# A change to a kernel

A Trainium2 kernel in raw Bass. Each change is traced through the code before it is run; then its result is given, and at the end why.

## The inputs

From the reference program:

~~~python
kernel_name = 'mk_xattn_seq_d1_seqx_r4_2f29ba'
~~~

The reference program's inputs, by name, type and shape:

~~~text
x: float32 [8, 256, 512]
ctx_2048: float32 [8, 256, 512]
L0_xattn_ln1_w: float32 [512]
L0_xattn_ln1_b: float32 [512]
L0_xattn_ln2_w: float32 [512]
L0_xattn_ln2_b: float32 [512]
L0_xattn_maa_x: float32 [512]
L0_xattn_maa_w1: float32 [512, 160]
L0_xattn_maa_w2: float32 [5, 32, 512]
L0_xattn_maa_stack: float32 [5, 512]
L0_xattn_time_decay: float32 [512]
L0_xattn_decay_w1: float32 [512, 64]
L0_xattn_decay_w2: float32 [64, 512]
L0_xattn_faaaa: float32 [32, 16]
L0_xattn_Wr: float32 [512, 512]
L0_xattn_Wk: float32 [512, 512]
L0_xattn_Wv: float32 [512, 512]
L0_xattn_Wg: float32 [512, 512]
L0_xattn_Wo: float32 [512, 512]
L0_xattn_gn_w: float32 [512]
L0_xattn_gn_b: float32 [512]
L0_xattn_ffn_maa_k: float32 [512]
L0_xattn_ffn_maa_r: float32 [512]
L0_xattn_ffn_Wk: float32 [512, 512]
L0_xattn_ffn_Wr: float32 [512, 512]
L0_xattn_ffn_Wv: float32 [512, 512]
~~~

## The kernel

This version passes the check below. Parts that the changes do not touch are left out, as marked.

~~~python
from contextlib import ExitStack
import numpy as np
import concourse.bass as bass
from concourse import mybir
ALU = mybir.AluOpType
ACT = mybir.ActivationFunctionType
AX = mybir.AxisListType
F32 = mybir.dt.float32
B, L, E, H = 8, 256, 512, 32
S = E // H
P = 128
C = E // P
T = L // P
HP = P // S
LORA, NMIX, DEC = 32, 5, 64
EPS = 1e-5
PAIRS = B // 2 - 1
(LN1_W, LN1_B, LN2_W, LN2_B, MAA_X, MAA_STACK, TIME_DECAY, FAAAA, GN_W, GN_B, FFN_MAA_K, FFN_MAA_R,
 PREV_ATT, PREV_FFN, NCOLS) = (0, 1, 2, 3, 4, 5, 10, 11, 12, 13, 14, 15, 16, 16 + B, 16 + 2 * B)
MIXES = (1, 0, 2, 3, 4)
DIRECT = ((0, 0, 4), (1, 0, 4), (2, 0, 4), (4, 0, 2), (4, 2, 2), (8, 0, 1), (8, 1, 1), (8, 2, 1), (8, 3, 1))
ND = len(DIRECT)
STATE = ((16, 0, 1), (16, 1, 1), (16, 2, 1), (16, 3, 1), (32, 0, 2), (32, 2, 2), (64, 0, 4), (128, 0, 4))
NS = len(STATE)
LEVELS = (16, 32, 64, 128)
SCHEDULE = (
    "f_stats", "b_direct0", "b_direct1", "f_norm", "b_direct2", "b_direct3", "f_lora", "b_direct4",
    "f_mix0", "b_direct5", "f_mix1", "f_dec1", "b_direct6", "f_dec2", "f_mix2", "b_direct7", "f_k", "b_direct8",
    "b_vtok", "b_ktok16", "b_kv0", "b_kv1", "b_apply0", "b_kv2", "b_apply1", "b_kv3", "b_apply2", "b_apply3",
    "f_mix3", "f_v",
    "b_ktok32", "b_kv4", "b_kv5", "b_apply4", "b_apply5", "b_ktok64", "f_mix4", "b_kv6", "b_apply6", "b_ktok128",
    "b_kv7", "b_apply7", "b_s0", "b_att", "f_r", "b_gn", "b_wo", "f_g", "b_norm2", "b_mix2", "b_ffn", "b_out",
)
def spread(ap, axis, n):
    shape = list(ap.shape)
    shape[axis] = n
    return ap.broadcast_to(shape)
def wkv_kernel(nc, x, cols, s0, w1, w2a, w2b, dw1, dw2, wk, wv, wr, wg, wo, fk, fr, fv, ident, headmask, tokmask, out):
    with ExitStack() as ctx:
        def sb(name, shape):
            return ctx.enter_context(nc.sbuf_tensor(name, shape, F32))
        def sem(name):
            return ctx.enter_context(nc.semaphore(name))
# ... lines 44 to 46 left out
        hm_s = sb("hm_s", [P, P])
        tm_s = sb("tm_s", [P, 7])
        u_s = sb("u_s", [P, C, P])
        w1_s = sb("w1_s", [P, C, NMIX * LORA])
        w2a_s = sb("w2a_s", [P, E])
        w2b_s = sb("w2b_s", [LORA, E])
        dw1_s = sb("dw1_s", [P, C, DEC])
        dw2_s = sb("dw2_s", [DEC, E])
        big = {n: sb(n + "_s", [P, C, E]) for n in ("wk", "wv", "wr", "wg", "wo", "fk", "fr", "fv")}
# ... lines 56 to 63 left out
        xhat = sb("xhat", [P, T, E])
        xnT = sb("xnT", [P, C, L + 1])
        sx = sb("sx", [P, C, L])
        xmix = sb("xmix", [P, 2, C, L])
        thA = sb("thA", [P, L])
        thB = sb("thB", [LORA, L])
        dech = sb("dech", [DEC, L])
        rT, kT, vT, wT, gT = (sb(n, [P, 2, C * L]) for n in ("rT", "kT", "vT", "wT", "gT"))
        pp = sb("pp", [P, 2, 1024])
        qs = sb("qs", [P, 512])
        acc = sb("acc", [P, C * L])
        tot = sb("tot", [P, 1024])
        vtok = sb("vtok", [P, T, E])
        kexp = sb("kexp", [P, 4, T, E])
        sring = pp
        s0bd = sb("s0bd", [P, C, HP, S])
        gsum = sb("gsum", [P, T * H])
        gvar = sb("gvar", [P, T * H])
        gve = sb("gve", [P, T * H])
        grs = sb("grs", [P, T * H])
        cen = sb("cen", [P, T, E])
        x1 = sb("x1", [P, T, E])
        qb = x1[:, :, :].rearrange("p t e -> p (t e)")
        st2 = sb("st2", [P, T, 6])
        mv2 = sb("mv2", [P, T, 2])
        ve2 = sb("ve2", [P, T])
        rs2 = sb("rs2", [P, T])
        xn2T = sb("xn2T", [P, C, L + 1])
        xhat2 = cen
        xk = kexp[:, 0, :, :].rearrange("p t e -> p (t e)").rearrange("p (c l) -> p c l", c=C)
        xr = kexp[:, 1, :, :].rearrange("p t e -> p (t e)").rearrange("p (c l) -> p c l", c=C)
# ... lines 95 to 98 left out
        sx2 = yb
        outt = kexp[:, 3, :, :]
        FA, FB, BA, BB = (ctx.enter_context(nc.psum_tensor(n, [P, 1024], F32)) for n in ("FA", "FB", "BA", "BB"))
# ... lines 102 to 116 left out
        s_ = {n: sem(n) for n in names}
        def blocks(ap, m):
            return ap.rearrange("p (n two m) -> p n two m", two=2, m=m)
        def totals(m):
            at = sum(C * L // q for q in (2, 4, 8, 16, 32, 64, 128) if q < m)
            return tot[:, at:at + C * L // m]
        def pslot(b, par, i):
            return pp[:, (i + par) % 2, :]
        block = ctx.enter_context(nc.Block())
        def walk(eng, steps):
            def run(front, back):
                for name in SCHEDULE:
                    which = front if name[0] == "f" else back
                    if name in steps and which is not None:
                        steps[name](*which)
            run((0, 0, 0), None)
            run((1, 1, 0), (0, 0, 0))
            with eng.Fori(0, PAIRS) as j:
                run((2 * j + 2, 0, j + 1), (2 * j + 1, 1, j))
                run((2 * j + 3, 1, j + 1), (2 * j + 2, 0, j + 1))
            run(None, (B - 1, 1, B // 2 - 1))
        def first(b):
            return isinstance(b, int) and b == 0
# ... lines 140 to 174 left out
        def _(pool):
# ... lines 176 to 182 left out
            def inverse_root(mv_ready, mv, ve, ve_ready, rs, rs_ready, b):
                pool.wait_ge(mv_ready, b + 1)
                nc.gpsimd.tensor_tensor(ve[:], mv, eps_s[:, 0:T], ALU.add).then_inc(ve_ready, 1)
                pool.wait_ge(ve_ready, b + 1)
                nc.gpsimd.tensor_tensor(rs[:], ve[:], half_s[:, 0:T], ALU.pow).then_inc(rs_ready, 1)
            def f_stats(b, par, n):
                inverse_root(s_["mv1_ready"], mv1[:, :, 1], ve1, s_["ve1_ready"], rs1, s_["rs1_ready"], b)
            def f_norm(b, par, n):
                pool.wait_ge(s_["xnT_ready"], b + 1)
                if not first(b):
                    pool.wait_ge(s_["mixm_ready"], NMIX * b)
                nc.gpsimd.tensor_tensor(sx[:], xnT[:, :, 0:L], xnT[:, :, 1:L + 1],
                                        ALU.subtract).then_inc(s_["sx_ready"], 1)
            def f_mix(j):
                def run(b, par, n):
                    pool.wait_ge(s_["mixm_ready"], NMIX * b + j + 1)
                    slot = xmix[:, (j + 1) % 2]
                    nc.gpsimd.tensor_tensor(slot, slot, xnT[:, :, 1:L + 1], ALU.add).then_inc(s_["mix_ready"], 1)
                return run
            def b_direct(i):
                m, c0, nc_ = DIRECT[i]
                def run(b, par, n):
                    r, k = rT[:, par, c0 * L:(c0 + nc_) * L], kT[:, par, c0 * L:(c0 + nc_) * L]
                    if m == 0:
                        pool.wait_ge(s_["r_ready"], b + 1)
                        pool.wait_ge(s_["k_ready"], b + 1)
                        if not first(b):
                            pool.wait_ge(s_["o_ready"], b)
                    elif m > 1 and c0 == 0:
                        pool.wait_ge(s_["step_ready"], 7 * b + {2: 1, 4: 2, 8: 3}[m])
                    if i >= 2:
                        pool.wait_ge(s_["score_ready"], ND * b + i - 1)
                    slot = pslot(b, par, i)
                    if m == 0:
                        ins = nc.gpsimd.tensor_tensor(slot, r, k, ALU.mult)
                    elif m == 1:
                        ins = nc.gpsimd.tensor_tensor(slot[:, 0:C * L // 2], blocks(r, 1)[:, :, 1, 0],
                                                      blocks(k, 1)[:, :, 0, 0], ALU.mult)
                    else:
                        ins = nc.gpsimd.tensor_tensor(
                            slot.rearrange("p (n i j) -> p n i j", i=m, j=m),
                            spread(blocks(r, m)[:, :, 1, :].unsqueeze(3), 3, m),
                            spread(blocks(k, m)[:, :, 0, :].unsqueeze(2), 2, m), ALU.mult)
                    ins.then_inc(s_["p_ready"], 1)
                return run
            def b_vtok(b, par, n):
                if not first(b):
                    pool.wait_ge(s_["o_ready"], b)
                nc.gpsimd.tensor_tensor(
# ... lines 232 to 242 left out
                                        ALU.mult).then_inc(s_["nrm_ready"], 1)
            def b_wo(b, par, n):
                inverse_root(s_["mv2_ready"], mv2[:, :, 1], ve2, s_["ve2_ready"], rs2, s_["rs2_ready"], b)
            def b_norm2(b, par, n):
                pool.wait_ge(s_["xn2T_ready"], b + 1)
                nc.gpsimd.tensor_tensor(sx2, xn2T[:, :, 0:L], xn2T[:, :, 1:L + 1],
                                        ALU.subtract).then_inc(s_["sx2_ready"], 1)
            steps = dict(f_stats=f_stats, f_norm=f_norm, b_vtok=b_vtok, b_gn=b_gn, b_wo=b_wo, b_norm2=b_norm2)
            steps.update({f"f_mix{j}": f_mix(j) for j in range(NMIX)})
            steps.update({f"b_direct{i}": b_direct(i) for i in range(ND)})
            walk(pool, steps)
        @block.tensor
        def _(pe):
# ... lines 256 to 267 left out
            def project(dst, weight, src):
                for c in range(C):
                    for q in range(C):
                        ins = nc.tensor.matmul(dst[:, c * L:(c + 1) * L], weight[:, q, c * P:(c + 1) * P],
                                               src[:, q, :], start=(q == 0), stop=(q == C - 1))
                return ins
# ... lines 274 to 288 left out
            def f_lora(b, par, n):
# ... lines 290 to 292 left out
                    pe.wait_ge(s_["g_ready"], b)
                    pe.wait_ge(s_["gate_ready"], b)
                for q in range(C):
                    nc.tensor.matmul(FB[:, 0:L], w1_s[:, q, 0:P], xmix[:, 0, q, :], start=(q == 0), stop=(q == C - 1))
                for q in range(C):
                    ins = nc.tensor.matmul(FB[0:LORA, 512:512 + L], w1_s[:, q, P:P + LORA], xmix[:, 0, q, :],
                                           start=(q == 0), stop=(q == C - 1))
                ins.then_inc(s_["lora_ready"], 1)
            def f_mix(j):
                i = MIXES[j]
                def run(b, par, n):
                    if j == 0:
                        loaded("w2", 32)
                        pe.wait_ge(s_["th_ready"], 2 * b + 2)
                    else:
                        pe.wait_ge(s_["mixm_ready"], NMIX * b + j)
                    for c in range(C):
                        if i < 4:
                            lhs, rhs = w2a_s[32 * i:32 * i + 32, c * P:(c + 1) * P], thA[32 * i:32 * i + 32, :]
                        else:
                            lhs, rhs = w2b_s[:, c * P:(c + 1) * P], thB[:, :]
                        ins = nc.tensor.matmul(FA[:, c * L:(c + 1) * L], lhs, rhs, start=True, stop=True)
                    ins.then_inc(s_["m2_ready"], 1)
                return run
            def f_dec1(b, par, n):
                loaded("dw", 32)
                pe.wait_ge(s_["mix_ready"], NMIX * b + 1)
                pe.wait_ge(s_["th_ready"], 2 * b + 2)
                for q in range(C):
                    ins = nc.tensor.matmul(FB[0:DEC, 0:L], dw1_s[:, q, :], xmix[:, 1, q, :],
                                           start=(q == 0), stop=(q == C - 1))
                ins.then_inc(s_["dec1_ready"], 1)
            def f_dec2(b, par, n):
# ... lines 326 to 330 left out
            def f_proj(read, j, weight, done):
                def run(b, par, n):
                    loaded(weight)
                    pe.wait_ge(s_["mix_ready"], NMIX * b + j + 1)
                    pe.wait_ge(s_[read], b + 1)
                    project(FB, big[weight], xmix[:, (j + 1) % 2]).then_inc(s_[done], 1)
                return run
            def b_direct(i):
                m, c0, nc_ = DIRECT[i]
                dst = BA if i % 2 == 0 else BB
                def run(b, par, n):
# ... lines 342 to 347 left out
                            pe.wait_ge(s_["relu_ready"], b)
                    else:
                        pe.wait_ge(s_["q_ready"], ND * b + i - 1)
                    slot = pslot(b, par, i)
                    if m == 0:
                        for c in range(C):
                            ins = nc.tensor.matmul(dst[:, c * L:(c + 1) * L], u_s[:, c, :], slot[:, c * L:(c + 1) * L],
# ... lines 355 to 365 left out
            def b_ktok(l):
                m = LEVELS[l]
                def run(b, par, n):
                    pe.wait_ge(s_["step_ready"], 7 * b + (4, 5, 6, 7)[l])
                    if l == 0:
                        pe.wait_ge(s_["vtok_ready"], b + 1)
                    else:
                        q = [i for i, st in enumerate(STATE) if st[0] == m][0]
                        pe.wait_ge(s_["s_ready"], NS * b + q)
                    src = kT[:, par, :]
                    if m < P:
                        ins = transpose_tokens(BA, src)
                    else:
                        for c in range(C):
                            ins = nc.tensor.transpose(BA[:, c * P:(c + 1) * P], src[:, c * L:c * L + P], ident_s[:])
                    ins.then_inc(s_["ktokT_ready"], 1)
                return run
            def pieces(q):
                m, c0, nc_ = STATE[q]
                nb = L // (2 * m)
                return [(j, c0 + j // nb, j % nb) for j in range(nc_ * nb)]
            def b_kv(q):
                m = STATE[q][0]
                def run(b, par, n):
                    pe.wait_ge(s_["ktok_ready"], 4 * b + LEVELS.index(m) + 1)
                    if q > 0 and STATE[q - 1][0] == m:
                        pe.wait_ge(s_["s_ready"], NS * b + q)
                    for j, c, i in pieces(q):
                        per = max(P // (2 * m), 1)
                        ins = nc.tensor.matmul(BA[:, j * P:(j + 1) * P], kexp[:, i % per, i // per, c * P:(c + 1) * P],
                                               vtok[:, i // per, c * P:(c + 1) * P], start=True, stop=True)
                    ins.then_inc(s_["kv_ready"], 1)
                return run
            def b_apply(q):
                m = STATE[q][0]
                def run(b, par, n):
                    if q == 0:
                        pe.wait_ge(s_["step_ready"], 7 * b + 4)
                    if q > 0 and STATE[q - 1][0] != m:
                        pe.wait_ge(s_["rstep_ready"], 4 * b + LEVELS.index(m))
                    pe.wait_ge(s_["s_ready"], NS * b + q + 1)
                    for j, c, i in pieces(q):
                        t0 = 2 * m * i + m
                        ins = nc.tensor.matmul(BB[:, c * L + t0:c * L + t0 + m], sring[:, q % 2, j * P:(j + 1) * P],
                                               rT[:, par, c * L + t0:c * L + t0 + m],
                                               start=(m == LEVELS[0] and c % 2 == 0 and i == 0), stop=False,
                                               skip_group_check=True)
                    ins.then_inc(s_["applied"], 1)
                return run
# ... lines 415 to 430 left out
            def b_wo(b, par, n):
                loaded("wo")
                pe.wait_ge(s_["y_ready"], b + 1)
                project_tokens(BA, big["wo"], yb).then_inc(s_["wo_ready"], 1)
            def b_norm2(b, par, n):
                pe.wait_ge(s_["xhat2_ready"], b + 1)
                transpose_channels(BA, xhat2).then_inc(s_["xhat2T_ready"], 1)
# ... lines 438 to 451 left out
                         f_r=f_proj("v_ready", 3, "wr", "projr_ready"), f_g=f_proj("r_ready", 4, "wg", "projg_ready"),
                         b_vtok=b_vtok, b_s0=b_s0, b_att=b_att, b_gn=b_gn, b_wo=b_wo, b_norm2=b_norm2,
                         b_ffn=b_ffn, b_out=b_out)
            steps.update({f"f_mix{j}": f_mix(j) for j in range(NMIX)})
            steps.update({f"b_direct{i}": b_direct(i) for i in range(ND)})
            steps.update({f"b_ktok{m}": b_ktok(l) for l, m in enumerate(LEVELS)})
            steps.update({f"b_kv{q}": b_kv(q) for q in range(NS)})
            steps.update({f"b_apply{q}": b_apply(q) for q in range(NS)})
            walk(pe, steps)
        @block.scalar
        def _(act):
# ... lines 463 to 495 left out
            def f_proj(done, dst, ready):
                def run(b, par, n):
                    act.wait_ge(s_[done], b + 1)
                    if not first(b):
                        act.wait_ge(s_["o_ready"], b - 1)
                    nc.scalar.copy(dst[:, par, :], FB[:]).then_inc(s_[ready], 1)
                return run
# ... lines 503 to 510 left out
            def b_ktok(l):
                m = LEVELS[l]
                def run(b, par, n):
                    act.wait_ge(s_["ktokT_ready"], 4 * b + l + 1)
                    if l == 0:
                        if not first(b):
                            act.wait_ge(s_["stored"], 16 * b)
                    else:
                        q = [i for i, st in enumerate(STATE) if st[0] == m][0]
                        act.wait_ge(s_["kv_ready"], NS * b + q)
                    if m < P:
                        at = {16: 0, 32: 4, 64: 6}[m]
                        for i in range(P // (2 * m)):
                            ins = nc.scalar.activation(kexp[:, i, :, :].rearrange("p t e -> p (t e)"), BA[:],
                                                       ACT.Copy, scale=tm_s[:, at + i:at + i + 1])
                    else:
                        ins = nc.scalar.copy(kexp[:, 0, 0, :], BA[:, 0:E])
                    ins.then_inc(s_["ktok_ready"], 1)
                return run
            def b_att(b, par, n):
# ... lines 531 to 540 left out
            def b_norm2(b, par, n):
                act.wait_ge(s_["xhat2T_ready"], b + 1)
                nc.scalar.activation(xn2T[:, :, 0:1], cols_s[:, :, bass.ds(PREV_FFN + b, 1)], ACT.Copy)
                for c in range(C):
                    ins = nc.scalar.activation(xn2T[:, c, 1:L + 1], BA[:, c * L:(c + 1) * L], ACT.Identity,
                                               bias=col(LN2_B)(c), scale=col(LN2_W)(c))
                ins.then_inc(s_["xn2T_ready"], 1)
# ... lines 548 to 563 left out
        def _(dve):
# ... lines 565 to 573 left out
            def norm(dst, src, mv, rs):
                for t in range(T):
                    ins = nc.vector.tensor_scalar(dst[:, t, :], src[:, t, :], mv[:, t, 0:1], rs[:, t:t + 1],
                                                  ALU.subtract, ALU.mult)
                return ins
# ... lines 579 to 583 left out
                if not first(b):
                    dve.wait_ge(s_["xhatT_ready"], b)
                norm(xhat, xt[:, par], mv1, rs1).then_inc(s_["xhat_ready"], 1)
            def f_lora(b, par, n):
                dve.wait_ge(s_["sx_ready"], b + 1)
                if not first(b):
                    dve.wait_ge(s_["projr_ready"], b)
                for c in range(C):
                    ins = nc.vector.scalar_tensor_tensor(out=xmix[:, 0, c, :], in0=sx[:, c, :],
                                                         scalar=cols_s[:, c, MAA_X:MAA_X + 1],
                                                         in1=xnT[:, c, 1:L + 1], op0=ALU.mult, op1=ALU.add)
                ins.then_inc(s_["xin_ready"], 1)
            slot_read = {1: ("lora_ready", 0), 2: ("dec1_ready", 0), 3: ("projk_ready", 0), 4: ("projv_ready", 0)}
            def f_mix(j):
                def run(b, par, n):
                    dve.wait_ge(s_["m2_ready"], NMIX * b + j + 1)
                    if j == 0:
                        if not first(b):
                            dve.wait_ge(s_["projg_ready"], b)
                    else:
                        dve.wait_ge(s_[slot_read[j][0]], b + 1)
                    for c in range(C):
                        at = MAA_STACK + MIXES[j]
                        ins = nc.vector.scalar_tensor_tensor(out=xmix[:, (j + 1) % 2, c, :],
                                                             in0=FA[:, c * L:(c + 1) * L],
                                                             scalar=cols_s[:, c, at:at + 1], in1=sx[:, c, :],
                                                             op0=ALU.add, op1=ALU.mult)
                    ins.then_inc(s_["mixm_ready"], 1)
                return run
# ... lines 613 to 616 left out
            def decay_keys(par, m):
                w = wT[:, par, :] if m == 1 else totals(m)
                k = blocks(kT[:, par, :], m)[:, :, 0, :]
                return nc.vector.tensor_tensor(k, k, spread(blocks(w, 1)[:, :, 1, :], 2, m), ALU.mult)
            def decay_receptances(par, m):
                w = wT[:, par, :] if m == 1 else totals(m)
                r = blocks(rT[:, par, :], m)[:, :, 1, :]
                return nc.vector.tensor_tensor(r, r, spread(blocks(w, 1)[:, :, 0, :], 2, m), ALU.mult)
            def decay_totals(par, m):
                w = wT[:, par, :] if m == 1 else totals(m)
                return nc.vector.tensor_tensor(totals(2 * m), blocks(w, 1)[:, :, 0, 0], blocks(w, 1)[:, :, 1, 0],
                                               ALU.mult)
            def b_direct(i):
                m, c0, nc_ = DIRECT[i]
                src = BA if i % 2 == 0 else BB
                cl = slice(c0 * L, (c0 + nc_) * L)
                def run(b, par, n):
# ... lines 634 to 639 left out
                        return
                    v = blocks(vT[:, par, cl], m)[:, :, 0, :]
                    a = blocks(acc[:, cl], m)[:, :, 1, :]
                    if m == 1:
                        dve.wait_ge(s_["w_ready"], b + 1)
                    dve.wait_ge(s_["p_ready"], ND * b + i + 1)
                    if c0 + nc_ == C:
                        if m > 1:
                            dve.wait_ge(s_["step_ready"], 7 * b + m.bit_length() - 1)
                        decay_totals(par, m)
                        decay_keys(par, m)
                        decay_receptances(par, m).then_inc(s_["step_ready"], 1)
                    dve.wait_ge(s_["score_ready"], ND * b + i + 1)
                    if m == 1:
                        nc.vector.tensor_tensor(qb[:, 0:512], src[:, 0:512], v.rearrange("p n m -> p (n m)"),
# ... lines 655 to 670 left out
            def b_ktok(l):
                m = LEVELS[l]
                def run(b, par, n):
                    if m == P:
                        return
                    dve.wait_ge(s_["step_ready"], 7 * b + 4 + l)
                    dve.wait_ge(s_["ktokT_ready"], 4 * b + l + 1)
                    decay_totals(par, m)
                    decay_keys(par, m).then_inc(s_["step_ready"], 1)
                return run
            def b_kv(q):
                m = STATE[q][0]
                width = 512 if m == P else 1024
                def run(b, par, n):
                    dve.wait_ge(s_["kv_ready"], NS * b + q + 1)
                    if q >= 2:
                        dve.wait_ge(s_["applied"], NS * b + q - 1)
                    nc.vector.tensor_tensor(sring[:, q % 2, 0:width].rearrange("p (n k) -> p n k", k=P),
                                            BA[:, 0:width].rearrange("p (n k) -> p n k", k=P),
                                            spread(hm_s[:, :].unsqueeze(1), 1, width // P),
                                            ALU.mult).then_inc(s_["s_ready"], 1)
                return run
            def b_apply(q):
                m = STATE[q][0]
                l = LEVELS.index(m)
                def run(b, par, n):
                    if q + 1 < NS and STATE[q + 1][0] == m:
                        return
                    dve.wait_ge(s_["applied"], NS * b + q + 1)
                    dve.wait_ge(s_["step_ready"], 7 * b + 4 + l)
                    if l:
                        dve.wait_ge(s_["rstep_ready"], 4 * b + l)
                    ins = decay_receptances(par, m)
                    ins.then_inc(s_["rstep_ready"], 1)
                return run
            def b_s0(b, par, n):
                dve.wait_ge(s_["o_ready"], b + 1)
# ... lines 708 to 726 left out
                                               op1=ALU.mult).then_inc(s_["y_ready"], 1)
            def b_wo(b, par, n):
                dve.wait_ge(s_["wo_ready"], b + 1)
                nc.vector.tensor_tensor(x1[:, :, :].rearrange("p t e -> p (t e)"), BA[:],
                                        xt[:, par].rearrange("p t e -> p (t e)"), ALU.add).then_inc(s_["x1_ready"], 1)
                dve.wait_ge(s_["x1_ready"], b + 1)
                stats(x1, st2, s_["st2_ready"], mv2, s_["mv2_ready"], b)
                dve.wait_ge(s_["rs2_ready"], b + 1)
                norm(xhat2, x1, mv2, rs2).then_inc(s_["xhat2_ready"], 1)
            def b_mix2(b, par, n):
                dve.wait_ge(s_["sx2_ready"], b + 1)
                for dst, at, ready in ((xr, FFN_MAA_R, "xr_ready"), (xk, FFN_MAA_K, "xk_ready")):
                    for c in range(C):
# ... lines 740 to 743 left out
            def b_out(b, par, n):
# ... lines 745 to 747 left out
                                               op1=ALU.mult).then_inc(s_["mul_ready"], 1)
                dve.wait_ge(s_["mul_ready"], b + 1)
                nc.vector.scalar_tensor_tensor(out=outt.rearrange("p t e -> p (t e)"), in0=rf, scalar=0.5,
                                               in1=x1[:, :, :].rearrange("p t e -> p (t e)"), op0=ALU.mult,
                                               op1=ALU.add).then_inc(s_["out_ready"], 1)
            dve.wait_ge(c_loaded, 16 * 5)
            steps = dict(f_stats=f_stats, f_norm=f_norm, f_lora=f_lora, f_g=f_g, b_s0=b_s0, b_att=b_att, b_gn=b_gn,
                         b_wo=b_wo, b_mix2=b_mix2, b_out=b_out)
            steps.update({f"f_mix{j}": f_mix(j) for j in range(NMIX)})
            steps.update({f"b_direct{i}": b_direct(i) for i in range(ND)})
            steps.update({f"b_ktok{m}": b_ktok(l) for l, m in enumerate(LEVELS)})
            steps.update({f"b_kv{q}": b_kv(q) for q in range(NS)})
            steps.update({f"b_apply{q}": b_apply(q) for q in range(NS)})
            walk(dve, steps)
def kernel(**inputs):
    import concourse.bacc as bacc
# ... lines 764 to 787 left out
    args = [nc.dram_tensor(k, v.shape, mybir.dt.from_np(v.dtype), kind="ExternalInput").ap()
            for k, v in arrays.items()]
    args.append(nc.dram_tensor("out", (B, L, E), F32, kind="ExternalOutput").ap())
# ... lines 791 to 794 left out
~~~

## The check

Each version is built for the chip and then run in the instruction-level simulator with its race detector on. The run must end, and the outputs must be finite and agree with the reference within bounds. A version can fail by a data race, a semaphore race, a deadlock, NaN or inf, wrong values, a read of memory that it has not written, or a refusal by the build. The simulator fills memory that was never written with NaN and refuses most reads of bytes that still belong to an earlier tile.

## Change 1, to the kernel above

~~~diff
--- before.py
+++ after.py
@@ -20,16 +20,24 @@
 MIXES = (1, 0, 2, 3, 4)
 DIRECT = ((0, 0, 4), (1, 0, 4), (2, 0, 4), (4, 0, 2), (4, 2, 2), (8, 0, 1), (8, 1, 1), (8, 2, 1), (8, 3, 1))
 ND = len(DIRECT)
-STATE = ((16, 0, 1), (16, 1, 1), (16, 2, 1), (16, 3, 1), (32, 0, 2), (32, 2, 2), (64, 0, 4), (128, 0, 4))
+LEVELS = (16, 32, 64, 128)
+STATE = tuple((m, tuple((c, i) for c in range(C) for i in range(L // (2 * m)))[4 * k:4 * k + 4])
+              for m in LEVELS for k in range(C * L // (8 * m)))
 NS = len(STATE)
-LEVELS = (16, 32, 64, 128)
+LEVEL_AT = {m: [p[0] for p in STATE].index(m) for m in LEVELS}
+KEYS_AT = {16: 0, 32: 0, 64: 2, 128: 3}
 SCHEDULE = (
-    "f_stats", "b_direct0", "b_direct1", "f_norm", "b_direct2", "b_direct3", "f_lora", "b_direct4",
-    "f_mix0", "b_direct5", "f_mix1", "f_dec1", "b_direct6", "f_dec2", "f_mix2", "b_direct7", "f_k", "b_direct8",
-    "b_vtok", "b_ktok16", "b_kv0", "b_kv1", "b_apply0", "b_kv2", "b_apply1", "b_kv3", "b_apply2", "b_apply3",
-    "f_mix3", "f_v",
-    "b_ktok32", "b_kv4", "b_kv5", "b_apply4", "b_apply5", "b_ktok64", "f_mix4", "b_kv6", "b_apply6", "b_ktok128",
-    "b_kv7", "b_apply7", "b_s0", "b_att", "f_r", "b_gn", "b_wo", "f_g", "b_norm2", "b_mix2", "b_ffn", "b_out",
+    "b_prod0", "b_prod1", "b_step1", "f_stats", "b_score0", "b_sum0", "f_norm", "b_prod2", "b_score1", "b_sum1",
+    "b_step2", "b_prod3", "b_prod4", "f_sx", "b_score2", "b_step4", "b_sum2", "f_xin", "b_prod5", "b_score3",
+    "b_sum3", "b_score4", "b_sum4", "b_prod6", "f_lora", "b_score5", "b_sum5", "b_prod7", "f_m20", "b_score6",
+    "f_mix0", "b_sum6", "f_add0", "b_prod8", "b_step8", "f_m21", "b_score7", "b_sum7", "f_dec1", "f_mix1", "f_add1",
+    "b_score8", "b_sum8", "b_s0bd",
+    "b_vtok", "b_ktok16", "f_m22", "f_mix2", "f_add2", "b_kv0", "b_kv1", "b_kv2", "b_apply0", "b_kv3", "b_apply1",
+    "b_kv4", "b_apply2", "b_kv5", "b_apply3", "b_kv6", "b_apply4", "b_kv7", "b_apply5", "b_apply6", "b_ktok32",
+    "b_apply7", "b_rstep16", "f_m23", "f_mix3", "f_add3", "b_kv8", "b_kv9", "b_kv10", "b_apply8", "b_kv11", "b_apply9",
+    "b_apply10", "b_ktok64", "b_apply11", "b_rstep32", "f_dec2", "b_kv12", "b_kv13", "b_apply12", "b_ktok128", "b_apply13", "b_rstep64",
+    "b_kv14", "b_apply14", "b_rstep128", "b_s0", "b_att", "f_k", "f_v", "b_gn", "f_m24", "f_mix4", "f_add4", "b_wo", "b_norm2",
+    "f_r", "b_ffn", "b_out", "f_g",
 )
 def spread(ap, axis, n):
     shape = list(ap.shape)
@@ -64,31 +72,31 @@
         xhat = sb("xhat", [P, T, E])
         xnT = sb("xnT", [P, C, L + 1])
         sx = sb("sx", [P, C, L])
-        xmix = sb("xmix", [P, 2, C, L])
+        xmix = sb("xmix", [P, 3, C, L])
         thA = sb("thA", [P, L])
         thB = sb("thB", [LORA, L])
         dech = sb("dech", [DEC, L])
         rT, kT, vT, wT, gT = (sb(n, [P, 2, C * L]) for n in ("rT", "kT", "vT", "wT", "gT"))
-        pp = sb("pp", [P, 2, 1024])
-        qs = sb("qs", [P, 512])
+        pp = sb("pp", [P, 3, 1024])
         acc = sb("acc", [P, C * L])
         tot = sb("tot", [P, 1024])
         vtok = sb("vtok", [P, T, E])
         kexp = sb("kexp", [P, 4, T, E])
-        sring = pp
+        sring = sb("sring", [P, 4, 512])
         s0bd = sb("s0bd", [P, C, HP, S])
         gsum = sb("gsum", [P, T * H])
         gvar = sb("gvar", [P, T * H])
         gve = sb("gve", [P, T * H])
         grs = sb("grs", [P, T * H])
-        cen = sb("cen", [P, T, E])
-        x1 = sb("x1", [P, T, E])
-        qb = x1[:, :, :].rearrange("p t e -> p (t e)")
+        cen = vtok
+        x1 = tot[:, :].rearrange("p (t e) -> p t e", t=T)
         st2 = sb("st2", [P, T, 6])
         mv2 = sb("mv2", [P, T, 2])
         ve2 = sb("ve2", [P, T])
         rs2 = sb("rs2", [P, T])
-        xn2T = sb("xn2T", [P, C, L + 1])
+        xn2T = sring[:, :, :].rearrange("p q k -> p (q k)")[:, 0:C * (L + 1)].rearrange("p (c l) -> p c l", c=C)
+        qb = kexp[:, 0, :, :].rearrange("p t e -> p (t e)")
+        qs = kexp[:, 1, 0, :]
         xhat2 = cen
         xk = kexp[:, 0, :, :].rearrange("p t e -> p (t e)").rearrange("p (c l) -> p c l", c=C)
         xr = kexp[:, 1, :, :].rearrange("p t e -> p (t e)").rearrange("p (c l) -> p c l", c=C)
@@ -120,8 +128,6 @@
         def totals(m):
             at = sum(C * L // q for q in (2, 4, 8, 16, 32, 64, 128) if q < m)
             return tot[:, at:at + C * L // m]
-        def pslot(b, par, i):
-            return pp[:, (i + par) % 2, :]
         block = ctx.enter_context(nc.Block())
         def walk(eng, steps):
             def run(front, back):
@@ -187,32 +193,30 @@
                 nc.gpsimd.tensor_tensor(rs[:], ve[:], half_s[:, 0:T], ALU.pow).then_inc(rs_ready, 1)
             def f_stats(b, par, n):
                 inverse_root(s_["mv1_ready"], mv1[:, :, 1], ve1, s_["ve1_ready"], rs1, s_["rs1_ready"], b)
-            def f_norm(b, par, n):
+            def f_sx(b, par, n):
                 pool.wait_ge(s_["xnT_ready"], b + 1)
                 if not first(b):
                     pool.wait_ge(s_["mixm_ready"], NMIX * b)
                 nc.gpsimd.tensor_tensor(sx[:], xnT[:, :, 0:L], xnT[:, :, 1:L + 1],
                                         ALU.subtract).then_inc(s_["sx_ready"], 1)
-            def f_mix(j):
+            def f_add(j):
                 def run(b, par, n):
                     pool.wait_ge(s_["mixm_ready"], NMIX * b + j + 1)
-                    slot = xmix[:, (j + 1) % 2]
+                    slot = xmix[:, j % 3]
                     nc.gpsimd.tensor_tensor(slot, slot, xnT[:, :, 1:L + 1], ALU.add).then_inc(s_["mix_ready"], 1)
                 return run
-            def b_direct(i):
+            def b_prod(i):
                 m, c0, nc_ = DIRECT[i]
                 def run(b, par, n):
                     r, k = rT[:, par, c0 * L:(c0 + nc_) * L], kT[:, par, c0 * L:(c0 + nc_) * L]
                     if m == 0:
                         pool.wait_ge(s_["r_ready"], b + 1)
                         pool.wait_ge(s_["k_ready"], b + 1)
-                        if not first(b):
-                            pool.wait_ge(s_["o_ready"], b)
                     elif m > 1 and c0 == 0:
                         pool.wait_ge(s_["step_ready"], 7 * b + {2: 1, 4: 2, 8: 3}[m])
-                    if i >= 2:
-                        pool.wait_ge(s_["score_ready"], ND * b + i - 1)
-                    slot = pslot(b, par, i)
+                    if i >= 3 or not first(b):
+                        pool.wait_ge(s_["score_ready"], ND * b + i - 2)
+                    slot = pp[:, i % 3, :]
                     if m == 0:
                         ins = nc.gpsimd.tensor_tensor(slot, r, k, ALU.mult)
                     elif m == 1:
@@ -225,7 +229,7 @@
                             spread(blocks(k, m)[:, :, 0, :].unsqueeze(2), 2, m), ALU.mult)
                     ins.then_inc(s_["p_ready"], 1)
                 return run
-            def b_vtok(b, par, n):
+            def b_s0bd(b, par, n):
                 if not first(b):
                     pool.wait_ge(s_["o_ready"], b)
                 nc.gpsimd.tensor_tensor(
@@ -243,13 +247,9 @@
                                         ALU.mult).then_inc(s_["nrm_ready"], 1)
             def b_wo(b, par, n):
                 inverse_root(s_["mv2_ready"], mv2[:, :, 1], ve2, s_["ve2_ready"], rs2, s_["rs2_ready"], b)
-            def b_norm2(b, par, n):
-                pool.wait_ge(s_["xn2T_ready"], b + 1)
-                nc.gpsimd.tensor_tensor(sx2, xn2T[:, :, 0:L], xn2T[:, :, 1:L + 1],
-                                        ALU.subtract).then_inc(s_["sx2_ready"], 1)
-            steps = dict(f_stats=f_stats, f_norm=f_norm, b_vtok=b_vtok, b_gn=b_gn, b_wo=b_wo, b_norm2=b_norm2)
-            steps.update({f"f_mix{j}": f_mix(j) for j in range(NMIX)})
-            steps.update({f"b_direct{i}": b_direct(i) for i in range(ND)})
+            steps = dict(f_stats=f_stats, f_sx=f_sx, b_s0bd=b_s0bd, b_gn=b_gn, b_wo=b_wo)
+            steps.update({f"f_add{j}": f_add(j) for j in range(NMIX)})
+            steps.update({f"b_prod{i}": b_prod(i) for i in range(ND)})
             walk(pool, steps)
         @block.tensor
         def _(pe):
@@ -293,12 +293,12 @@
                     pe.wait_ge(s_["g_ready"], b)
                     pe.wait_ge(s_["gate_ready"], b)
                 for q in range(C):
-                    nc.tensor.matmul(FB[:, 0:L], w1_s[:, q, 0:P], xmix[:, 0, q, :], start=(q == 0), stop=(q == C - 1))
+                    nc.tensor.matmul(FB[:, 0:L], w1_s[:, q, 0:P], xmix[:, 2, q, :], start=(q == 0), stop=(q == C - 1))
                 for q in range(C):
-                    ins = nc.tensor.matmul(FB[0:LORA, 512:512 + L], w1_s[:, q, P:P + LORA], xmix[:, 0, q, :],
+                    ins = nc.tensor.matmul(FB[0:LORA, 512:512 + L], w1_s[:, q, P:P + LORA], xmix[:, 2, q, :],
                                            start=(q == 0), stop=(q == C - 1))
                 ins.then_inc(s_["lora_ready"], 1)
-            def f_mix(j):
+            def f_m2(j):
                 i = MIXES[j]
                 def run(b, par, n):
                     if j == 0:
@@ -319,7 +319,7 @@
                 pe.wait_ge(s_["mix_ready"], NMIX * b + 1)
                 pe.wait_ge(s_["th_ready"], 2 * b + 2)
                 for q in range(C):
-                    ins = nc.tensor.matmul(FB[0:DEC, 0:L], dw1_s[:, q, :], xmix[:, 1, q, :],
+                    ins = nc.tensor.matmul(FB[0:DEC, 0:L], dw1_s[:, q, :], xmix[:, 0, q, :],
                                            start=(q == 0), stop=(q == C - 1))
                 ins.then_inc(s_["dec1_ready"], 1)
             def f_dec2(b, par, n):
@@ -333,9 +333,9 @@
                     loaded(weight)
                     pe.wait_ge(s_["mix_ready"], NMIX * b + j + 1)
                     pe.wait_ge(s_[read], b + 1)
-                    project(FB, big[weight], xmix[:, (j + 1) % 2]).then_inc(s_[done], 1)
-                return run
-            def b_direct(i):
+                    project(FB, big[weight], xmix[:, j % 3]).then_inc(s_[done], 1)
+                return run
+            def b_score(i):
                 m, c0, nc_ = DIRECT[i]
                 dst = BA if i % 2 == 0 else BB
                 def run(b, par, n):
@@ -348,7 +348,7 @@
                             pe.wait_ge(s_["relu_ready"], b)
                     else:
                         pe.wait_ge(s_["q_ready"], ND * b + i - 1)
-                    slot = pslot(b, par, i)
+                    slot = pp[:, i % 3, :]
                     if m == 0:
                         for c in range(C):
                             ins = nc.tensor.matmul(dst[:, c * L:(c + 1) * L], u_s[:, c, :], slot[:, c * L:(c + 1) * L],
@@ -370,8 +370,7 @@
                     if l == 0:
                         pe.wait_ge(s_["vtok_ready"], b + 1)
                     else:
-                        q = [i for i, st in enumerate(STATE) if st[0] == m][0]
-                        pe.wait_ge(s_["s_ready"], NS * b + q)
+                        pe.wait_ge(s_["s_ready"], NS * b + LEVEL_AT[m])
                     src = kT[:, par, :]
                     if m < P:
                         ins = transpose_tokens(BA, src)
@@ -380,33 +379,30 @@
                             ins = nc.tensor.transpose(BA[:, c * P:(c + 1) * P], src[:, c * L:c * L + P], ident_s[:])
                     ins.then_inc(s_["ktokT_ready"], 1)
                 return run
-            def pieces(q):
-                m, c0, nc_ = STATE[q]
-                nb = L // (2 * m)
-                return [(j, c0 + j // nb, j % nb) for j in range(nc_ * nb)]
             def b_kv(q):
-                m = STATE[q][0]
+                m, pairs = STATE[q]
+                bank, per = BA[:, q % 2 * 512:], max(P // (2 * m), 1)
                 def run(b, par, n):
                     pe.wait_ge(s_["ktok_ready"], 4 * b + LEVELS.index(m) + 1)
-                    if q > 0 and STATE[q - 1][0] == m:
-                        pe.wait_ge(s_["s_ready"], NS * b + q)
-                    for j, c, i in pieces(q):
-                        per = max(P // (2 * m), 1)
-                        ins = nc.tensor.matmul(BA[:, j * P:(j + 1) * P], kexp[:, i % per, i // per, c * P:(c + 1) * P],
+                    if q >= LEVEL_AT[m] + 2:
+                        pe.wait_ge(s_["s_ready"], NS * b + q - 1)
+                    for j, (c, i) in enumerate(pairs):
+                        ins = nc.tensor.matmul(bank[:, j * P:(j + 1) * P],
+                                               kexp[:, KEYS_AT[m] + i % per, i // per, c * P:(c + 1) * P],
                                                vtok[:, i // per, c * P:(c + 1) * P], start=True, stop=True)
                     ins.then_inc(s_["kv_ready"], 1)
                 return run
             def b_apply(q):
-                m = STATE[q][0]
+                m, pairs = STATE[q]
                 def run(b, par, n):
                     if q == 0:
                         pe.wait_ge(s_["step_ready"], 7 * b + 4)
-                    if q > 0 and STATE[q - 1][0] != m:
+                    elif q == LEVEL_AT[m]:
                         pe.wait_ge(s_["rstep_ready"], 4 * b + LEVELS.index(m))
                     pe.wait_ge(s_["s_ready"], NS * b + q + 1)
-                    for j, c, i in pieces(q):
+                    for j, (c, i) in enumerate(pairs):
                         t0 = 2 * m * i + m
-                        ins = nc.tensor.matmul(BB[:, c * L + t0:c * L + t0 + m], sring[:, q % 2, j * P:(j + 1) * P],
+                        ins = nc.tensor.matmul(BB[:, c * L + t0:c * L + t0 + m], sring[:, q % 4, j * P:(j + 1) * P],
                                                rT[:, par, c * L + t0:c * L + t0 + m],
                                                start=(m == LEVELS[0] and c % 2 == 0 and i == 0), stop=False,
                                                skip_group_check=True)
@@ -452,8 +448,8 @@
                          f_r=f_proj("v_ready", 3, "wr", "projr_ready"), f_g=f_proj("r_ready", 4, "wg", "projg_ready"),
                          b_vtok=b_vtok, b_s0=b_s0, b_att=b_att, b_gn=b_gn, b_wo=b_wo, b_norm2=b_norm2,
                          b_ffn=b_ffn, b_out=b_out)
-            steps.update({f"f_mix{j}": f_mix(j) for j in range(NMIX)})
-            steps.update({f"b_direct{i}": b_direct(i) for i in range(ND)})
+            steps.update({f"f_m2{j}": f_m2(j) for j in range(NMIX)})
+            steps.update({f"b_score{i}": b_score(i) for i in range(ND)})
             steps.update({f"b_ktok{m}": b_ktok(l) for l, m in enumerate(LEVELS)})
             steps.update({f"b_kv{q}": b_kv(q) for q in range(NS)})
             steps.update({f"b_apply{q}": b_apply(q) for q in range(NS)})
@@ -515,16 +511,16 @@
                     if l == 0:
                         if not first(b):
                             act.wait_ge(s_["stored"], 16 * b)
-                    else:
-                        q = [i for i, st in enumerate(STATE) if st[0] == m][0]
-                        act.wait_ge(s_["kv_ready"], NS * b + q)
+                        act.wait_ge(s_["acc_ready"], (ND - 1) * (b + 1))
+                    else:
+                        act.wait_ge(s_["kv_ready"], NS * b + LEVEL_AT[LEVELS[1]])
                     if m < P:
                         at = {16: 0, 32: 4, 64: 6}[m]
                         for i in range(P // (2 * m)):
-                            ins = nc.scalar.activation(kexp[:, i, :, :].rearrange("p t e -> p (t e)"), BA[:],
+                            ins = nc.scalar.activation(kexp[:, KEYS_AT[m] + i, :, :].rearrange("p t e -> p (t e)"), BA[:],
                                                        ACT.Copy, scale=tm_s[:, at + i:at + i + 1])
                     else:
-                        ins = nc.scalar.copy(kexp[:, 0, 0, :], BA[:, 0:E])
+                        ins = nc.scalar.copy(kexp[:, KEYS_AT[m], 0, :], BA[:, 0:E])
                     ins.then_inc(s_["ktok_ready"], 1)
                 return run
             def b_att(b, par, n):
@@ -584,27 +580,25 @@
                 if not first(b):
                     dve.wait_ge(s_["xhatT_ready"], b)
                 norm(xhat, xt[:, par], mv1, rs1).then_inc(s_["xhat_ready"], 1)
-            def f_lora(b, par, n):
+            def f_xin(b, par, n):
                 dve.wait_ge(s_["sx_ready"], b + 1)
                 if not first(b):
-                    dve.wait_ge(s_["projr_ready"], b)
-                for c in range(C):
-                    ins = nc.vector.scalar_tensor_tensor(out=xmix[:, 0, c, :], in0=sx[:, c, :],
+                    dve.wait_ge(s_["projv_ready"], b)
+                for c in range(C):
+                    ins = nc.vector.scalar_tensor_tensor(out=xmix[:, 2, c, :], in0=sx[:, c, :],
                                                          scalar=cols_s[:, c, MAA_X:MAA_X + 1],
                                                          in1=xnT[:, c, 1:L + 1], op0=ALU.mult, op1=ALU.add)
                 ins.then_inc(s_["xin_ready"], 1)
-            slot_read = {1: ("lora_ready", 0), 2: ("dec1_ready", 0), 3: ("projk_ready", 0), 4: ("projv_ready", 0)}
+            slot_read = (("projr_ready", 1), ("projg_ready", 1), ("lora_ready", 0), ("dec1_ready", 0), ("projk_ready", 0))
             def f_mix(j):
                 def run(b, par, n):
                     dve.wait_ge(s_["m2_ready"], NMIX * b + j + 1)
-                    if j == 0:
-                        if not first(b):
-                            dve.wait_ge(s_["projg_ready"], b)
-                    else:
-                        dve.wait_ge(s_[slot_read[j][0]], b + 1)
+                    used, behind = slot_read[j]
+                    if not (first(b) and behind):
+                        dve.wait_ge(s_[used], b + 1 - behind)
                     for c in range(C):
                         at = MAA_STACK + MIXES[j]
-                        ins = nc.vector.scalar_tensor_tensor(out=xmix[:, (j + 1) % 2, c, :],
+                        ins = nc.vector.scalar_tensor_tensor(out=xmix[:, j % 3, c, :],
                                                              in0=FA[:, c * L:(c + 1) * L],
                                                              scalar=cols_s[:, c, at:at + 1], in1=sx[:, c, :],
                                                              op0=ALU.add, op1=ALU.mult)
@@ -626,7 +620,21 @@
                 w = wT[:, par, :] if m == 1 else totals(m)
                 return nc.vector.tensor_tensor(totals(2 * m), blocks(w, 1)[:, :, 0, 0], blocks(w, 1)[:, :, 1, 0],
                                                ALU.mult)
-            def b_direct(i):
+            def b_step(m):
+                last = max(i for i, piece in enumerate(DIRECT) if piece[0] == m)
+                def run(b, par, n):
+                    dve.wait_ge(s_["p_ready"], ND * b + last + 1)
+                    if m == 1:
+                        dve.wait_ge(s_["w_ready"], b + 1)
+                        if not first(b):
+                            dve.wait_ge(s_["out_ready"], b)
+                    else:
+                        dve.wait_ge(s_["step_ready"], 7 * b + m.bit_length() - 1)
+                    decay_totals(par, m)
+                    decay_keys(par, m)
+                    decay_receptances(par, m).then_inc(s_["step_ready"], 1)
+                return run
+            def b_sum(i):
                 m, c0, nc_ = DIRECT[i]
                 src = BA if i % 2 == 0 else BB
                 cl = slice(c0 * L, (c0 + nc_) * L)
@@ -640,15 +648,6 @@
                         return
                     v = blocks(vT[:, par, cl], m)[:, :, 0, :]
                     a = blocks(acc[:, cl], m)[:, :, 1, :]
-                    if m == 1:
-                        dve.wait_ge(s_["w_ready"], b + 1)
-                    dve.wait_ge(s_["p_ready"], ND * b + i + 1)
-                    if c0 + nc_ == C:
-                        if m > 1:
-                            dve.wait_ge(s_["step_ready"], 7 * b + m.bit_length() - 1)
-                        decay_totals(par, m)
-                        decay_keys(par, m)
-                        decay_receptances(par, m).then_inc(s_["step_ready"], 1)
                     dve.wait_ge(s_["score_ready"], ND * b + i + 1)
                     if m == 1:
                         nc.vector.tensor_tensor(qb[:, 0:512], src[:, 0:512], v.rearrange("p n m -> p (n m)"),
@@ -679,29 +678,24 @@
                     decay_keys(par, m).then_inc(s_["step_ready"], 1)
                 return run
             def b_kv(q):
-                m = STATE[q][0]
-                width = 512 if m == P else 1024
                 def run(b, par, n):
                     dve.wait_ge(s_["kv_ready"], NS * b + q + 1)
-                    if q >= 2:
-                        dve.wait_ge(s_["applied"], NS * b + q - 1)
-                    nc.vector.tensor_tensor(sring[:, q % 2, 0:width].rearrange("p (n k) -> p n k", k=P),
-                                            BA[:, 0:width].rearrange("p (n k) -> p n k", k=P),
-                                            spread(hm_s[:, :].unsqueeze(1), 1, width // P),
+                    if q >= 4:
+                        dve.wait_ge(s_["applied"], NS * b + q - 3)
+                    nc.vector.tensor_tensor(sring[:, q % 4, :].rearrange("p (n k) -> p n k", k=P),
+                                            BA[:, q % 2 * 512:q % 2 * 512 + 512].rearrange("p (n k) -> p n k", k=P),
+                                            spread(hm_s[:, :].unsqueeze(1), 1, 4),
                                             ALU.mult).then_inc(s_["s_ready"], 1)
                 return run
-            def b_apply(q):
-                m = STATE[q][0]
-                l = LEVELS.index(m)
-                def run(b, par, n):
-                    if q + 1 < NS and STATE[q + 1][0] == m:
-                        return
-                    dve.wait_ge(s_["applied"], NS * b + q + 1)
+            def b_rstep(l):
+                m = LEVELS[l]
+                last = max(q for q in range(NS) if STATE[q][0] == m)
+                def run(b, par, n):
+                    dve.wait_ge(s_["applied"], NS * b + last + 1)
                     dve.wait_ge(s_["step_ready"], 7 * b + 4 + l)
                     if l:
                         dve.wait_ge(s_["rstep_ready"], 4 * b + l)
-                    ins = decay_receptances(par, m)
-                    ins.then_inc(s_["rstep_ready"], 1)
+                    decay_receptances(par, m).then_inc(s_["rstep_ready"], 1)
                 return run
             def b_s0(b, par, n):
                 dve.wait_ge(s_["o_ready"], b + 1)
@@ -727,13 +721,16 @@
                                                op1=ALU.mult).then_inc(s_["y_ready"], 1)
             def b_wo(b, par, n):
                 dve.wait_ge(s_["wo_ready"], b + 1)
-                nc.vector.tensor_tensor(x1[:, :, :].rearrange("p t e -> p (t e)"), BA[:],
+                nc.vector.tensor_tensor(x1.rearrange("p t e -> p (t e)"), BA[:],
                                         xt[:, par].rearrange("p t e -> p (t e)"), ALU.add).then_inc(s_["x1_ready"], 1)
                 dve.wait_ge(s_["x1_ready"], b + 1)
                 stats(x1, st2, s_["st2_ready"], mv2, s_["mv2_ready"], b)
                 dve.wait_ge(s_["rs2_ready"], b + 1)
                 norm(xhat2, x1, mv2, rs2).then_inc(s_["xhat2_ready"], 1)
-            def b_mix2(b, par, n):
+            def b_norm2(b, par, n):
+                dve.wait_ge(s_["xn2T_ready"], b + 1)
+                nc.vector.tensor_tensor(sx2, xn2T[:, :, 0:L], xn2T[:, :, 1:L + 1],
+                                        ALU.subtract).then_inc(s_["sx2_ready"], 1)
                 dve.wait_ge(s_["sx2_ready"], b + 1)
                 for dst, at, ready in ((xr, FFN_MAA_R, "xr_ready"), (xk, FFN_MAA_K, "xk_ready")):
                     for c in range(C):
@@ -748,16 +745,17 @@
                                                op1=ALU.mult).then_inc(s_["mul_ready"], 1)
                 dve.wait_ge(s_["mul_ready"], b + 1)
                 nc.vector.scalar_tensor_tensor(out=outt.rearrange("p t e -> p (t e)"), in0=rf, scalar=0.5,
-                                               in1=x1[:, :, :].rearrange("p t e -> p (t e)"), op0=ALU.mult,
+                                               in1=x1.rearrange("p t e -> p (t e)"), op0=ALU.mult,
                                                op1=ALU.add).then_inc(s_["out_ready"], 1)
             dve.wait_ge(c_loaded, 16 * 5)
-            steps = dict(f_stats=f_stats, f_norm=f_norm, f_lora=f_lora, f_g=f_g, b_s0=b_s0, b_att=b_att, b_gn=b_gn,
-                         b_wo=b_wo, b_mix2=b_mix2, b_out=b_out)
+            steps = dict(f_stats=f_stats, f_norm=f_norm, f_xin=f_xin, f_g=f_g, b_s0=b_s0, b_att=b_att, b_gn=b_gn,
+                         b_wo=b_wo, b_norm2=b_norm2, b_out=b_out)
             steps.update({f"f_mix{j}": f_mix(j) for j in range(NMIX)})
-            steps.update({f"b_direct{i}": b_direct(i) for i in range(ND)})
+            steps.update({f"b_sum{i}": b_sum(i) for i in range(ND)})
+            steps.update({f"b_step{m}": b_step(m) for m in (1, 2, 4, 8)})
             steps.update({f"b_ktok{m}": b_ktok(l) for l, m in enumerate(LEVELS)})
             steps.update({f"b_kv{q}": b_kv(q) for q in range(NS)})
-            steps.update({f"b_apply{q}": b_apply(q) for q in range(NS)})
+            steps.update({f"b_rstep{m}": b_rstep(l) for l, m in enumerate(LEVELS)})
             walk(dve, steps)
 def kernel(**inputs):
     import concourse.bacc as bacc
~~~

### Trace

1. The hunks in order.
 - `STATE` becomes 4-block groups; `LEVEL_AT` and `KEYS_AT` are new, and `SCHEDULE` is rewritten.
 - Buffers: `xmix` and `pp` get three slots, `sring` its own four. `cen` aliases `vtok`, `x1` aliases `tot`, `xn2T` aliases `sring`, and `qb`/`qs` alias `kexp` 0 and 1.
 - Pool: `f_sx`, `f_add`, `b_prod` and `b_s0bd` are renamed or moved. The `sx2` subtraction leaves Pool.
 - PE: `f_lora` reads slot 2 and `f_dec1` slot 0. `b_kv` alternates the two banks of `BA`; `b_apply` uses `sring[q % 4]`.
 - ACT: `b_ktok` gets new waits and slots.
 - DVE: `b_step` is split from `b_sum`, `b_rstep` from `b_apply`; `f_xin`, `slot_read`, `b_kv` and `b_norm2` change.

2. `STATE` by hand. m=16 has nb=8, so 32 pairs and 8 groups; m=32 gives 4 groups, m=64 gives 2 and m=128 gives 1. NS is 15 and `LEVEL_AT` is 0, 8, 12, 14. The schedule names `b_kv0` to `b_kv14`, `b_apply0` to `b_apply14`, nine each of prod, score and sum, four steps and four rsteps. No printed step is dropped.

3. `pp[:, i % 3]`: ND=9 divides by 3, so slots stay aligned across batches. Does Pool overwrite a slot before PE reads it? `b_prod` waits `score_ready >= 9b+i-2`, meaning score i-3 is complete; at b=1, i=0 this is 7, the previous batch's score 6, also slot 0. The removed `o_ready` wait guarded the old `sring = pp`, which is gone. Closed.

4. `b_step`: m=1 waits `p_ready >= 9b+2`, so products 0 and 1 have read the undecayed r and k, and it also waits `w_ready`. m=2 waits 9b+3 and `step_ready` 7b+1; m=4 waits 9b+5 and 7b+2; m=8 waits 9b+9 and 7b+3. Pool's m=2, 4, 8 products wait steps 1, 2, 3. The steps total 4, `b_ktok` adds 3, and 7 per batch is kept.

5. `xmix` slots: j=0..4 use 0, 1, 2, 0, 1, and xin uses 2. Could xin of batch b overwrite the v mix of b-1? It waits `projv_ready >= b`. j=0 waits `projr_ready` b, j=1 `projg_ready` b, j=2 `lora_ready` b+1, j=3 `dec1_ready` b+1, j=4 `projk_ready` b+1. Each is the last reader of that slot, and `f_k` precedes `f_mix4` in the schedule.

6. `b_kv` on `BA`. Group q writes bank q%2, 4×128 fp32 = 2 KiB, one bank. For q ≥ LEVEL_AT+2 it waits `s_ready` NS·b+q-1, so group q-2 in the same bank is evacuated. The first two groups of a level follow `ktok_ready`, after ACT has read `BA`; the PE transposes before that wait `s_ready` 8, 12 and 14, so every older read is over. Could DVE read and PE write one bank together? At q=10: `s_ready` 9 means group 8 is done, while DVE may be reading group 9 in bank 1 as PE writes bank 0. The Trainium skill's PSUM page says different banks do not collide.

7. `sring`: DVE at q ≥ 4 waits `applied` NS·b+q-3, so apply q-4 is complete. For q<4 of the next batch, `b_rstep128` had already waited `applied` 15. `b_apply` waits `s_ready` q+1. Its start flag fires at (c=0,i=0) in q=0 and (c=2,i=0) in q=4, each the first write of its `BB` bank, so no partial sum loses its bits.

8. `KEYS_AT`: level 16 fills `kexp` 0..3, 32 fills 0 and 1, 64 fills 2, 128 fills 3. ACT waits only `kv_ready` NS·b+8 for the upper levels. That suffices: slots 2 and 3 were last read by the level-16 groups, and no two upper levels share a slot. Indices for m=64: `kexp[:, 2, i]`, i in 0,1; for m=128: `kexp[:, 3, 0]`. They match the writes.

9. `qb`/`qs` in `kexp` 0 and 1. Can `b_sum1` overwrite `xk` while `b_ffn` of the last batch reads it? DVE waits `score_ready`, and PE issued those scores after `b_ffn`; the TensorE page states matmuls complete in program order. Then ACT's level-16 keys must not overwrite a live `qb`: ACT waits `acc_ready >= 8(b+1)`. The increments lie in lines left out; the factor fits i=1..8. `outt` in slot 3 stays behind `stored`.

10. `x1` in `tot`: `b_wo` writes it after `wo_ready`, behind the attention chain, when the last totals have been read by `b_rstep128`. The next `totals(2)` write is in `b_step1`, which waits `out_ready` b. Closed by that new line.

11. `cen` in `vtok`: DVE has waited `applied` 15, hence kv14, before `b_att`. The next ACT write of `vtok` follows PE's `b_vtok`, after the `xhat2` transposes on the same in-order engine; ACT's wait there is not printed.

12. `xn2T` in `sring`: 4·257=1028 of 2048 columns. ACT writes after `xhat2T_ready`, and PE's transposes come after apply14. DVE reads it under `xn2T_ready`. The next `sring` write follows the next scores, behind PE's use of `xk` and `xr`. `sx2` is now written and awaited on DVE through `sx2_ready`, and its target `yb` was read by the output projection, awaited by `wo_ready`.

13. Deadlock: each engine runs a subsequence of one list, so it is enough that each printed producer is earlier. `b_ktok32` precedes `b_apply7` but needs `s_ready` 8 (kv7, earlier) and `step_ready` 7b+5 (DVE's `b_ktok16`, earlier), not apply7. `b_rstep16` needs apply7, earlier; apply8 needs that rstep. apply12 needs rstep32, apply14 rstep64; both earlier. `f_lora` needs the previous run's `f_g`. No cycle.

14. Space grows by 16384 − 14352 = 2032 bytes per partition. Buffers in lines left out prevent a total; the printed ones plus likely constants come near, but under, 208 KiB.

15. Weighing: no printed fault remains. The riskiest new access is `qb` inside `kexp`, closed by the `acc_ready` wait before the key writes; the residual doubt is unseen waits and space. The forecast is a pass.

Verdict before the run: it passes the check (chance of passing: 77 in 100).

### Result

The version passed the check.

## Why change 1 passed

A near version failed with a data race:

~~~text
RaceCondition: Single-core race (core 0)
WRITE(tot) without proper synchronization with prior op READ(tot) which is DVE instruction #148, but this WRITE is only synchronized with DVE instructions through #147.
Prior Instruction I-3133 : DVE TensorScalarPtr wait:S[mul_ready]>=1 out=[dt.float32@kexp_set+3072:[[4096, 128], [1, 1024]]] in=[dt.float32@kexp_set+2048:[[4096, 128], [1, 1024]], 0.5, dt.float32@tot_set:[[1024, 128], [1, 1024]]] op0=AluOpType.mult reverse0=False op1=AluOpType.add reverse1=False apply_transpose=False is_tensor_scalar_addr=False is_scalar_tensor_tensor=True is_tensor_tensor_scan=False negate_second_output=False  update:S[out_ready]++1
[cut]
~~~

From that version to this one:

~~~diff
--- before.py
+++ after.py
@@ -627,4 +627,6 @@
                     if m == 1:
                         dve.wait_ge(s_["w_ready"], b + 1)
+                        if not first(b):
+                            dve.wait_ge(s_["out_ready"], b)
                     else:
                         dve.wait_ge(s_["step_ready"], 7 * b + m.bit_length() - 1)
~~~

The most fragile new access is `x1`, which change 1 lays over `tot`: `x1 = tot[:, :].rearrange("p (t e) -> p t e", t=T)`. The last read of `x1` in a batch is in `b_out`, as `in1=x1.rearrange("p t e -> p (t e)")`, and that instruction increments `out_ready`. The next batch's first write of `tot` is `decay_totals(par, 1)` in `b_step`, also on DVE.

Without the added lines, the waits before that write (`p_ready`, `w_ready`) stand for Pool's products and the decay `wT` and say nothing of `b_out`. The near version's message shows this. The prior op is I-3133, DVE, which waits `mul_ready`, reads `tot_set` and updates `out_ready`. It is DVE instruction #148, and the later write is synchronized only through #147. The writer's own line is cut; it is likely `decay_totals` at m == 1.

The rule comes from the message: one engine's program order does not count as synchronization for this write after a read. The passing version adds `if not first(b): dve.wait_ge(s_["out_ready"], b)`. `b_out` of batch b-1 raises `out_ready` to b, so the wait covers exactly that read. At batch 0 no earlier read exists. In the old kernel `x1` was its own buffer, so `tot` had no such reader.

On a chip. No chip run of this version is shown, and a pass in the simulator leaves that open.

The trace in hindsight. The forecast was right. Step 10 decided it: it names the `out_ready` wait as what separates `x1` from the next totals. Step 15 ranked `qb` in `kexp` as riskiest instead, whereas the near version broke at `x1` in `tot`.

Step 13 is incomplete in "each engine runs a subsequence of one list, so it is enough that each printed producer is earlier": `walk` repeats the list, with the f names on the front batch and the b names on the back batch, so some producers stand later in the list but in an earlier run, such as that of `projv_ready` b. Its conclusion holds for the repeated list.

The pass settles the doubts of steps 9, 11 and 14 for the simulator and the build: `acc_ready` increments, the wait before the `vtok` write, and space. Those steps rested on left-out lines; "likely constants" in step 14 was a guess.

To carry over. When a change lays one buffer over another, find the last read under one name and the next batch's first write under the other, and check for a wait or an explicit drain that covers that read, even when both run on DVE.
